# A change to a kernel

A Trainium2 kernel in raw Bass. Each change is traced through the code before it is run; then its result is given, and at the end why.

## The inputs

From the reference program:

~~~python
kernel_name = 'mk_vit_tower_postln_d4_tok_img768_r4_2fa9ba'
~~~

The reference program's inputs, by name, type and shape:

~~~text
x: float32 [64, 3, 96, 96]
L0_tok_W_proj: float32 [192, 768]
L0_tok_b_proj: float32 [192]
L0_attn_W_up: float32 [192, 576]
L0_attn_conv_w: float32 [288, 1, 4]
L0_attn_conv_b: float32 [288]
L0_attn_Wq: float32 [288, 288]
L0_attn_Wk: float32 [288, 288]
L0_attn_Wv: float32 [288, 288]
L0_attn_Wi: float32 [864, 8]
L0_attn_bi: float32 [8]
L0_attn_Wf: float32 [864, 8]
L0_attn_bf: float32 [8]
L0_attn_norm_w: float32 [288]
L0_attn_skip: float32 []
L0_attn_W_down: float32 [288, 192]
L0_ffn_w_in: float32 [1024, 192]
L0_ffn_g_in: float32 [192]
L0_ffn_w_out: float32 [192, 512]
L0_ffn_g_out: float32 [512]
L1_attn_w_qkv: float32 [576, 192]
L1_attn_b_qkv: float32 [576]
L1_attn_w_proj: float32 [192, 192]
L1_attn_b_proj: float32 [192]
L1_attn_projection: float32 [64, 16]
L1_ffn_ln1_g: float32 [192]
L1_ffn_ln1_b: float32 [192]
L1_ffn_qkv_w: float32 [192, 576]
L1_ffn_qkv_b: float32 [576]
L1_ffn_proj_w: float32 [192, 192]
L1_ffn_proj_b: float32 [192]
L1_ffn_ln2_g: float32 [192]
L1_ffn_ln2_b: float32 [192]
L1_ffn_gate_w: float32 [192, 8]
L1_ffn_w1: float32 [8, 192, 768]
L1_ffn_b1: float32 [8, 768]
L1_ffn_w2: float32 [8, 768, 192]
L1_ffn_b2: float32 [8, 192]
L2_attn_W_mem: float32 [192, 204]
L2_attn_conv_k: float32 [4, 1, 204]
L2_attn_W_q: float32 [192, 768]
L2_attn_theta_d_raw: float32 [1, 1, 12, 16, 4]
L2_attn_decay_slopes: float32 [12]
L2_attn_score_scale: float32 [12]
L2_attn_tanh_scale: float32 [12]
L2_attn_W_re: float32 [12, 16, 96]
L2_attn_W_im: float32 [12, 16, 96]
L2_attn_norm_scale: float32 [1, 1, 12, 16]
L2_attn_gate_W: float32 [192, 12]
L2_attn_gate_b: float32 [12]
L2_attn_skip_down_W: float32 [192, 48]
L2_attn_skip_up_W: float32 [48, 1152]
L2_attn_highway_scale: float32 [1, 1, 12, 1]
L2_attn_out_W: float32 [576, 192]
L2_ffn_gate_w: float32 [16, 192]
L2_ffn_shared_wg: float32 [2, 192, 768]
L2_ffn_shared_wu: float32 [2, 192, 768]
L2_ffn_shared_wd: float32 [2, 768, 192]
L2_ffn_wg: float32 [16, 192, 768]
L2_ffn_wu: float32 [16, 192, 768]
L2_ffn_wd: float32 [16, 768, 192]
L3_attn_w_in: float32 [576, 192]
L3_attn_w_out: float32 [192, 192]
L3_ffn_router_w: float32 [192, 8]
L3_ffn_wi: float32 [8, 192, 768]
L3_ffn_wo: float32 [8, 768, 192]
~~~

## The kernel

This version passes the check below. Parts that the changes do not touch are left out, as marked.

~~~python
from contextlib import ExitStack
import concourse.bass as bass
from concourse import mybir
F32 = mybir.dt.float32
BF16 = mybir.dt.bfloat16
ALU = mybir.AluOpType
ACT = mybir.ActivationFunctionType
AX = mybir.AxisListType.X
AXY = mybir.AxisListType.XY
D = 192
CH = 96
IMG = 36
T = 3 * IMG
NT = 22
G = 2
NP = NT // G
# ... lines 17 to 20 left out
BLOCK = 128
# ... lines 22 to 24 left out
WAY = 4
# ... lines 26 to 37 left out
    def then(self, ins, sem=None):
# ... lines 39 to 52 left out
        self.psum, self.bank, self.cst = cst.get("psum"), 0, cst
        self.own, self.before = [], cst.get("semaphores", [])
# ... lines 55 to 66 left out
        banks = self.psum[:, self.bank:self.bank + size // 512, :].rearrange("p a n -> p (a n)")
# ... lines 68 to 79 left out
    def sems(self, *names):
        return [self.sem(n) for n in names]
# ... lines 82 to 90 left out
    def __init__(self, nc, A, cst, plans, side=None):
        self.side = side
        self.nc, self.ctx, self.cst = nc, ExitStack(), cst
        self.A, self.plans = A, plans
# ... lines 95 to 136 left out
        self.st = S.sb("nst", [T, NT, 6])
# ... lines 138 to 140 left out
        self.done, self.var, self.root, self.inv = S.sems("n_done", "n_var", "n_root", "n_inv")
    def add(self, L, y, x=None):
        dve = L.eng
        L.then(dve.tensor_tensor(self.h[:, bass.ds(L.it * G, G), :], (x or self.hx)[:], y, ALU.add))
        L.end()
        for u in range(G):
            t = bass.ds(L.it * G + u, 1)
            ins = dve.bn_stats(self.st[:, t, :].rearrange("p a n -> p (a n)"), self.h[:, t, :].rearrange("p a n -> p (a n)"))
        ins.then_inc(self.done, 1)
# ... lines 150 to 178 left out
        ins = make(L.u)
# ... lines 180 to 190 left out
    def add(self, L, y, x=None):
        dve, u = L.eng, L.u
        t = bass.ds(L.it * G + u, 1)
        ht = self.h[:, t, :].rearrange("p a n -> p (a n)")
        L.then(dve.tensor_tensor(ht, ht if x is None else x[:, u, :], y, ALU.add))
        L.end()
        dve.bn_stats(self.st[:, t, :].rearrange("p a n -> p (a n)"), ht).then_inc(self.done, 1)
# ... lines 198 to 218 left out
        py = S.ps([128, 4, 512])
# ... lines 220 to 255 left out
def weights_mlstm(S, A):
    NH, DH, INNER, MC = 8, 36, 288, 3
    wup = S.sb("wup", [128, 2, 2 * MC * 128])
    wupT = S.sb("wupT", [CH, MC, D])
    wq = S.sb("wq", [128, MC, 512])
# ... lines 261 to 299 left out
def stage_mlstm(nc, A, h, cst):
    NH, DH, INNER, MC = 8, 36, 288, 3
    QS = DH ** -0.5
    ident = cst["ident"]
    with Stage(nc, "ml", cst) as S:
# ... lines 305 to 316 left out
        scale = S.sb("scale", [128, 2, MC, C])
# ... lines 318 to 332 left out
        bank = lambda b: S.psum[:, b, :]
# ... lines 334 to 339 left out
        def cols(u):
            return slice(u * T, u * T + T)
# ... lines 342 to 345 left out
        with nc.Block() as block:
# ... lines 347 to 352 left out
            def _(pool):
# ... lines 354 to 361 left out
                F = Chain(pool, s_fix)
# ... lines 363 to 650 left out
            def _(dve):
# ... lines 652 to 695 left out
                def weigh(p):
                    for u in range(G):
                        dve.wait_ge(p_s, 2 * p + u + 1)
                        for a in range(2):
                            dve.wait_ge(c_e, 4 * p + 2 * u + a + 1)
                            dve.scalar_tensor_tensor(cc[:, u, a], bank(4 * u + 2 + a)[0:T, 0:4 * T], QS, dd[:, u, a],
                                                     ALU.mult, ALU.mult).then_inc(c_c, 1)
# ... lines 703 to 740 left out
                def add(p):
                    dve.wait_ge(p_y, p + 1)
                    here = h[:, 2 * p:2 * p + 2, :]
                    dve.tensor_tensor(here, here, bank(5)[0:T, 0:G * D].rearrange("p (u n) -> p u n", u=G), ALU.add).then_inc(c_add, 1)
                    dve.wait_ge(c_add, p + 1)
                    for u in range(G):
                        rest.look(dve, 2 * p + u)
# ... lines 748 to 750 left out
                W = Chain(dve, s_mean)
# ... lines 752 to 816 left out
        self.bufs, self.bank, self.K = cst["ahead"]["bf"], S.psum[:, 7, :], None
        self.line, self.fixed, self.summed, self.total, self.scaled, self.rounded = S.sems(
            "b_line", "b_fixed", "b_summed", "b_total", "b_scaled", "b_rounded")
# ... lines 820 to 864 left out
def stage_bitffn(nc, A, h, cst):
    TOP = 127.0 / 1e-5
    ident, side, half = cst["ident"], cst["side"], cst["half"]
    with Stage(nc, "bf", cst) as S:
# ... lines 869 to 877 left out
        SUM, PEAK, RSTD, RW, STEP, INV, SCALE, DEQ = range(8)
        groups = ((0, 4), (4, 10), (10, NT))
        rest = Rest(S, h, ((0, 8), (8, 18), (18, NT)))
        bank = lambda b: S.psum[:, b, :]
# ... lines 882 to 1036 left out
                def power(t):
                    act.wait_ge(v_y, t + 1)
                    if t >= 2:
                        act.wait_ge(a_sq, t - 1)
                    act.activation(sq[:, t % 2], y[:, t // G % 2, t % G], ACT.Square, accum_out=second(SUM, t, t + 1)).then_inc(a_sq, 1)
# ... lines 1042 to 1083 left out
                def scales(of, a, b):
                    L.then(dve.scalar_tensor_tensor(of(SCALE, a, b), of(RSTD, a, b), TOP, of(INV, a, b), ALU.mult, ALU.min))
                    return dve.reciprocal(of(INV, a, b), of(SCALE, a, b))
# ... lines 1087 to 1122 left out
                def add(p):
                    dve.wait_ge(p_out, 2 * p + 2)
                    dve.wait_ge(g_dm, p + 1)
                    for t in (2 * p, 2 * p + 1):
                        dve.scalar_tensor_tensor(h[:, t, :], bank(7)[0:T, t % G * D:t % G * D + D], second(DEQ, t, t + 1), h[:, t, :],
                                                 ALU.mult, ALU.add).then_inc(v_add, 1)
                    for t in (2 * p, 2 * p + 1):
                        dve.wait_ge(v_add, t + 1)
                        rest.look(dve, t)
# ... lines 1132 to 1176 left out
    def __init__(self, S, h, groups, mv=None):
        self.h, self.groups, self.K = h, groups, None
        self.st = S.sb("rst", [T, NT, 6])
# ... lines 1180 to 1182 left out
        self.seen, self.var, self.root, self.line = S.sems("r_seen", "r_var", "r_root", "r_line")
    def look(self, dve, t):
        dve.bn_stats(self.st[:, t, :], self.h[:, t, :]).then_inc(self.seen, 1)
    def gather(self, dve, g):
        a, b = self.groups[g]
        if self.K is None:
            self.K = Chain(dve, self.line)
        dve.wait_ge(self.seen, b)
        for t in range(a, b):
            ins = dve.bn_aggr(self.mv[:, t, :], self.st[:, t, :])
        self.K.then(ins)
        dve.tensor_scalar(self.vt[:, 0, a:b], self.mv[:, a:b, 1], LN_EPS, None, ALU.add).then_inc(self.var, 1)
        dve.tensor_copy(self.var_out[:, a:b], self.mv[:, a:b, 1])
    def power(self, pool, g):
        a, b = self.groups[g]
        pool.wait_ge(self.var, g + 1)
        pool.tensor_tensor(self.r[:, a:b], self.vt[:, 0, a:b], self.half[0:T, 0:b - a], ALU.pow).then_inc(self.root, 1)
# ... lines 1200 to 1213 left out
def stage_performer(nc, A, h, cst):
    NH, DH, GR, M = 12, 16, 3, 64
    ident, same = cst["ident"], cst["same"]
    with Stage(nc, "pf", cst) as S:
# ... lines 1218 to 1231 left out
        bank = lambda b: S.psum[:, b, :]
        PO, PT, BX, BY, OY = 3, 4, 5, 6, 7
# ... lines 1234 to 1237 left out
        def cols(u):
            return slice(u * T, u * T + T)
# ... lines 1240 to 1249 left out
        with nc.Block() as block:
# ... lines 1251 to 1257 left out
            def _(pool):
# ... lines 1259 to 1262 left out
                F = Chain(pool, s_fix)
# ... lines 1264 to 1413 left out
            def _(act):
# ... lines 1415 to 1419 left out
                def projected(p):
# ... lines 1421 to 1423 left out
                    for i, (x, done) in enumerate(((q, c_q), (k_, c_k))):
                        for m, b in enumerate((BY, BX)):
                            act.activation(x[:, m, :], bank(b)[0:CH, i * C:i * C + C], ACT.Identity, bias=bq[:, 2 * i + m:2 * i + m + 1],
                                           scale=0.5).then_inc(done, 1)
# ... lines 1428 to 1459 left out
                for p in range(NP):
                    more = p + 1 < NP
# ... lines 1462 to 1470 left out
            def _(dve):
# ... lines 1472 to 1502 left out
                def add(p):
                    dve.wait_ge(p_y, p + 1)
                    dve.wait_ge(c_hb, p + 1)
                    here = h[:, 2 * p:2 * p + 2, :]
                    dve.tensor_tensor(here, here, bank(OY)[0:T, 0:2 * D].rearrange("p (u n) -> p u n", u=G), ALU.add).then_inc(c_y, 1)
                    dve.wait_ge(c_y, p + 1)
                    for u in range(G):
                        rest.look(dve, 2 * p + u)
# ... lines 1511 to 1537 left out
class Moments:
    def __init__(self, S, name, src, mv):
        self.src, self.mv = src, mv
        self.st = S.sb(name + "_st", [T, NT, 6])
        self.vt = S.sb(name + "_vt", [T, 2, NT])
        self.seen, self.var, self.root, self.ready = S.sems(*(f"{name}_{n}" for n in ("seen", "var", "root", "ready")))
    def look(self, dve, t):
        ins = dve.bn_stats(self.st[:, t, :], self.src[:, t, :])
        if t == NT - 1:
            ins.then_inc(self.seen, 1)
# ... lines 1548 to 1580 left out
def stage_attention(nc, A, h, cst):
    NH, DH, GR = 12, 16, 3
    ident, side = cst["ident"], cst["side"]
    kind, NX, TOP = "gelu", 8, 2
    NS = FULLS[kind] + HALVES[kind]
    gates, spots = cst["gates"], cst["spots"]
    rows = cst["xT"][0:T].rearrange("p a n -> p (a n)")[:, 0:NT * LAST].rearrange("p (t n) -> p t n", n=LAST)
    wg, iota, earlier, ones, upto, steps, gb = [cst[k] for k in ("wg" + kind, "iota", "earlier", "ones", "upto", "steps", "gb")]
    with Stage(nc, "at", cst) as S:
# ... lines 1590 to 1602 left out
        st, mv = S.sb("st", [T, NT, 6]), S.sb("mv", [T, NT, 2])
        var, rs = S.sb("var", [T, 2, NT]), S.sb("rs", [T, 2, NT])
# ... lines 1605 to 1623 left out
        bank = lambda b: S.psum[:, b, :]
        TR, PO, BX, BY, OY = 3, 4, 5, 6, 7
# ... lines 1626 to 1632 left out
        ASK, RANK, COUNT = 2 * D, 2 * D + G * NX, 2 * D + 2 * G * NX
        def cols(u):
            return slice(u * T, u * T + T)
# ... lines 1636 to 1641 left out
        with nc.Block(no_gpsimd_drain=True) as block:
# ... lines 1643 to 1657 left out
            def _(pool):
                F = Chain(pool, s_fix)
# ... lines 1660 to 1665 left out
                def power(p):
                    a, b = G * p, G * p + G
                    pool.wait_ge(r_var, p + 1)
                    pool.tensor_tensor(rs[:, 0, a:b], var[:, 0, a:b], cst["half"][0:T, 0:G], ALU.pow).then_inc(r_root, 1)
                    pool.wait_ge(r_root, 2 * p + 1)
                    pool.tensor_tensor(rs[:, 1, a:b], var[:, 1, a:b], rs[:, 0, a:b], ALU.mult).then_inc(r_root, 1)
# ... lines 1672 to 1691 left out
            def _(pe):
# ... lines 1693 to 1813 left out
                for p in range(NP):
                    more = p + 1 < NP
# ... lines 1816 to 1845 left out
            def _(act):
# ... lines 1847 to 1907 left out
                for p in range(NP):
                    more = p + 1 < NP
# ... lines 1910 to 1935 left out
            def _(dve):
# ... lines 1937 to 1961 left out
                def add(p):
                    dve.wait_ge(p_y, p + 1)
                    if 1 <= p <= NP:
                        dve.tensor_copy(lo[:, G * (p - 1):G * p], bank(OY)[0:T, ASK:ASK + G * NX].rearrange("p (t e) -> p t e", e=NX)
                                        ).then_inc(c_lo, 1)
                    if p >= 2:
                        a = G * (p - 2)
                        got = bank(OY)[0:T, RANK:RANK + G * NX].rearrange("p (t e) -> p t e", e=NX)
                        V.then(dve.tensor_tensor(prod[:, p % 2], chose[:, a:a + G], got.unsqueeze(2).broadcast_to([T, G, TOP, NX]), ALU.mult))
                    if p == NP + 1:
                        V.then(dve.tensor_scalar(nb[:, 0:1], bank(OY)[0:NX, COUNT:COUNT + 1], (HALF_BLOCK - 1) / 2, 1.0 / HALF_BLOCK,
                                                 ALU.add, ALU.mult))
                    if p >= NP:
                        dve.sem_inc(c_y, 1)
                        return
                    dve.tensor_tensor(side[:, 2 * p:2 * p + 2, :], h[:, 2 * p:2 * p + 2, :],
                                      bank(OY)[0:T, 0:2 * D].rearrange("p (u n) -> p u n", u=G), ALU.add).then_inc(c_y, 1)
                    dve.wait_ge(c_y, p + 1)
                    for t in range(G * p, G * p + G):
                        ins = dve.bn_stats(st[:, t, :], side[:, t, :])
                    V.then(ins)
                    for t in range(G * p, G * p + G):
                        ins = dve.bn_aggr(mv[:, t, :], st[:, t, :])
                    V.then(ins)
                    dve.tensor_scalar(var[:, 1, G * p:G * p + G], mv[:, G * p:G * p + G, 0], -1.0, None, ALU.mult)
                    dve.tensor_scalar(var[:, 0, G * p:G * p + G], mv[:, G * p:G * p + G, 1], LN_EPS, None, ALU.add).then_inc(r_var, 1)
# ... lines 1988 to 2100 left out
def lay_halves(kind, then, dve, cst, up, slot, past, room, own, odd, E):
    count, mine, owner, place = cst["count"], cst["mine"], cst["owner"], cst["place"]
    F, HV = FULLS[kind], HALVES[kind]
# ... lines 2104 to 2137 left out
def make_route(kind):
    E, TOP = {"gelu": (8, 2), "swiglu": (16, 2), "relu": (8, 1)}[kind]
    WIDE = 2 if kind == "gelu" else 4
    gelu = kind == "gelu"
    def stage_route(nc, A, h, cst):
        ident, side, mv, gates, xT, spots, owner, place, mine = [
            cst[k] for k in "ident side mv gates xT spots owner place mine".split()]
        rows = xT[0:T].rearrange("p a n -> p (a n)")[:, 0:NT * LAST].rearrange("p (t n) -> p t n", n=LAST) if gelu else cst["hw"]
        groups = [(t, min(t + WIDE, NT)) for t in range(0, NT, WIDE)]
        NG = len(groups)
        group_of = [t // WIDE for t in range(0, NT, G)]
        with Stage(nc, "rt_" + kind, cst) as S:
            wg, iota, before, ones, count, upto, steps, gb = [
# ... lines 2151 to 2180 left out
            with nc.Block(no_gpsimd_drain=True) as block:
# ... lines 2182 to 2193 left out
                def _(pe):
# ... lines 2195 to 2204 left out
                    def logits(p):
# ... lines 2206 to 2210 left out
                        for u in range(G):
                            o, cols = (2 * p + u - groups[g][0]) * E, slice(u * T, (u + 1) * T)
# ... lines 2213 to 2271 left out
                def _(dve):
# ... lines 2273 to 2339 left out
                    dve.tensor_copy(nbT[:], nb[:, 2:4].unsqueeze(2).broadcast_to([E, 2, 128])).then_inc(c_nb, 1)
# ... lines 2341 to 2351 left out
class Combine:
    def __init__(self, S, h, kind, groups):
        cst = S.cst
        self.h, self.groups, self.cst, self.K = h, groups, cst, None
        self.TOP, self.gates, self.half = 2, cst["gates"], cst["half"]
        first = spare_rows(kind)
        self.rows = cst["ys"][first:first + self.TOP * TOK].rearrange("(c n) d -> n c d", c=self.TOP)
        self.got = S.sb("got", [T, WAY, self.TOP, D])
        self.st, self.mv = S.sb("cst", [T, NT, 6]), S.sb("cmv", [T, NT, 2])
        self.vt, self.r = S.sb("cvt", [T, 2, NT]), S.sb("cr", [T, 2, NT])
        self.landed = cst["got"]
        counts = cst.setdefault("got_before", [0] * WAY)
        self.due = []
        for t in range(NT):
            counts[t % WAY] += 16 if own(t) == T else 32
            self.due.append(counts[t % WAY])
        self.added, self.seen, self.line, self.var, self.root, self.leveled = S.sems(
            "c_added", "c_seen", "c_line", "c_var", "c_root", "c_leveled")
    def fetch(self, sp, t):
        if t >= WAY:
            sp.wait_ge(self.added, self.TOP * (t - WAY + 1))
        n, got, landed = own(t), self.got[:, t % WAY], self.landed[t % WAY]
# ... lines 2374 to 2379 stand in the diff
            dve.scalar_tensor_tensor(self.h[:, t, :], self.got[:, t % WAY, c, :], self.gates[:, t, c:c + 1], self.h[:, t, :],
                                     ALU.mult, ALU.add).then_inc(self.added, 1)
            dve.wait_ge(self.added, self.TOP * t + c + 1)
        dve.bn_stats(self.st[:, t, :], self.h[:, t, :]).then_inc(self.seen, 1)
    def gather(self, dve, g):
        a, b = self.groups[g]
        if self.K is None:
            self.K = Chain(dve, self.line)
        dve.wait_ge(self.seen, b)
        for t in range(a, b):
            ins = dve.bn_aggr(self.mv[:, t, :], self.st[:, t, :])
        self.K.then(ins)
        dve.tensor_scalar(self.vt[:, 1, a:b], self.mv[:, a:b, 0], -1.0, None, ALU.mult)
        dve.tensor_scalar(self.vt[:, 0, a:b], self.mv[:, a:b, 1], LN_EPS, None, ALU.add).then_inc(self.var, 1)
# ... lines 2394 to 2397 left out
    def power(self, pool, g):
        a, b = self.groups[g]
        pool.wait_ge(self.var, g + 1)
        pool.tensor_tensor(self.r[:, 0, a:b], self.vt[:, 0, a:b], self.half[0:T, 0:b - a], ALU.pow).then_inc(self.root, 1)
        pool.wait_ge(self.root, 2 * g + 1)
        pool.tensor_tensor(self.r[:, 1, a:b], self.vt[:, 1, a:b], self.r[:, 0, a:b], ALU.mult).then_inc(self.root, 1)
    def level(self, act, g):
        act.wait_ge(self.root, 2 * g + 2)
        for t in range(*self.groups[g]):
            act.activation(self.h[:, t, :], self.h[:, t, :], ACT.Identity, bias=self.r[:, 1, t:t + 1],
                           scale=self.r[:, 0, t:t + 1]).then_inc(self.leveled, 1)
PAIRS = [(2 * p, 2 * p + 2) for p in range(NP)]
DEEP = 3
KEPT = 8
# ... lines 2412 to 2439 left out
def make_blocks(kind):
# ... lines 2441 to 2450 left out
    KY, KT = KEPT if last else 4, 2 * KEPT
# ... lines 2452 to 2458 left out
    def stage_blocks(nc, A, h, cst):
# ... lines 2460 to 2464 left out
        with Stage(nc, "bl_" + kind, cst) as S:
# ... lines 2466 to 2475 left out
            st = S.sb("st", [128, KEPT, 6])
# ... lines 2477 to 2481 left out
            banks = [S.ps([128, 2, 512]) for j in range(3)]
            dn, tp = S.ps([128, 2, 256]), S.ps([128, 2, 256])
            s_w = S.sems(*(f"w1{i}" for i in range(DEEP1)))
            s_x = S.sems(*(f"x{i}" for i in range(XR)))
            s_st, before = cst["stored"][0:KY], cst["stored_before"][0:KY]
            for x in range(KY):
                cst["stored_before"][x] += 16 * ((NB + KY - 1 - x) // KY)
            s_all, s_w2, p_T, c_T, s_up, c_h, p_h, s_hid, s_dn, c_y, c_line, c_var, g_root, c_z, c_to = S.sems(
# ... lines 2490 to 2496 left out
            with nc.Block(no_gpsimd_drain=True) as block:
# ... lines 2498 to 2538 left out
                def _(pool):
                    def power(n):
                        x = n % KEPT
                        pool.wait_ge(c_var, n + 1)
                        pool.tensor_tensor(rt[:, x:x + 1], vt[:, x:x + 1], cst["half"][:, 0:1], ALU.pow).then_inc(g_root, 1)
# ... lines 2544 to 2644 left out
                def _(act):
                    if tables:
                        tables.scalar(act)
                    for n, item in enumerate(items):
# ... lines 2649 to 2662 left out
                        else:
                            for i, pair in enumerate(TILES):
                                for side, m in enumerate(pair):
                                    for a, load in enumerate(item.loads):
                                        cols = slice(0, BLOCK) if item.full else half[a]
# ... lines 2668 to 2755 left out
def stage_halved(nc, A, h, cst):
# ... lines 2757 to 2771 left out
    with Stage(nc, "bl_" + kind, cst) as S:
# ... lines 2773 to 2783 left out
        banks = [S.ps([128, 2, 512]) for j in range(2)]
# ... lines 2785 to 2787 left out
        s_st, before = cst["stored"][0:KY], cst["stored_before"][0:KY]
        for x in range(KY):
            cst["stored_before"][x] += 16 * ((NB + KY - 1 - x) // KY)
        s_all, s_w2, p_T, c_T, s_up, s_silu, s_hid, p_h, c_h, s_dn, c_y, c_line, c_to = S.sems(
# ... lines 2792 to 3019 left out
def stage_shared(nc, A, h, cst):
    HID, KC = 768, 6
    N, W = SHARED, 2 * BLOCK
    NC = TOK // W
    E, TOP = 16, 2
    NS = FULLS["swiglu"] + HALVES["swiglu"]
    ident, xT = cst["ident"], cst["xT"]
    gates, spots, rows = cst["gates"], cst["spots"], cst["hw"]
    wg, iota, before, ones, upto, steps = [cst[k] for k in ("wgswiglu", "iota", "earlier", "ones", "upto", "steps")]
    with Stage(nc, "shared", cst) as S:
# ... lines 3030 to 3057 left out
        ASK, RANK = 192, 192
# ... lines 3059 to 3065 left out
        with nc.Block(no_gpsimd_drain=True) as block:
# ... lines 3067 to 3083 left out
            def _(pe):
# ... lines 3085 to 3092 left out
                def rise(n):
                    x, cols = n // NC, slice(n % NC * W, n % NC * W + W)
# ... lines 3095 to 3113 left out
                def logits(p, n):
                    for u in range(G):
                        cols = slice(p * C + u * T, p * C + u * T + T)
# ... lines 3117 to 3119 left out
                def ranks(p, n):
                    pe.wait_ge(c_m, p + 1)
                    got = spare(n, 1, T, RANK, RANK + 2 * E)
# ... lines 3123 to 3171 left out
            def _(dve):
# ... lines 3173 to 3182 left out
                def ranked(p, n):
                    a, b = 2 * p, 2 * p + 2
                    got = spare(n, 1, T, RANK, RANK + 2 * E).rearrange("p (t e) -> p t e", e=E)
                    K.then(dve.tensor_tensor(prod[:, a:b], chose[:, a:b], got.unsqueeze(2).broadcast_to([T, 2, TOP, E]), ALU.mult))
                def gather(n):
                    x, c = n // NC, n % NC
                    dve.wait_ge(s_dn, n + 1)
                    if n:
                        dve.wait_ge(s_acc, n)
                    if n < NP:
                        asked(n)
                    if 2 <= n < NP + 2:
                        ranked(n - 2, n)
                    if n == COUNT:
                        K.then(dve.tensor_scalar(nb[:, 0:1], spare(n, 0, E, ASK, ASK + 1), (HALF_BLOCK - 1) / 2, 1.0 / HALF_BLOCK, ALU.add, ALU.mult))
                    if n == BASES:
                        K.then(dve.tensor_copy(laid[:], spare(n, 0, 128, ASK, ASK + 4 * E)))
                    for u in range(G):
                        st = acc[:, c, u, :]
                        if x == 0:
                            ins = dve.tensor_scalar(st, dn[:, n % 2, u, 0:D], 1.0 / N, None, ALU.mult)
                        else:
                            ins = dve.scalar_tensor_tensor(st, dn[:, n % 2, u, 0:D], 1.0 / N, st, ALU.mult, ALU.add)
                    ins.then_inc(s_acc, 1)
# ... lines 3207 to 3274 left out
def tables_spectral(S, A):
    NH, M = 12, 4
    ta = S.sb("ta", [T, D, M])
    slope = S.sb("slope", [T, 2, NH])
    wint = S.sb("wint", [T, D, M])
    return (ta, slope, wint), [(ta[:].rearrange("p a b -> p (a b)"), bcast(A["sp_theta"], T)), (slope[:, 0, :], bcast(A["sp_slope"], T))]
def weights_spectral(S, A):
    NH, M, NM, ND = 12, 4, 204, 216
    F = D * M
# ... lines 3284 to 3286 left out
    wq = S.sb("wq", [128, 2, F])
# ... lines 3288 to 3296 left out
    theta = S.sb("theta", [T, D, M])
# ... lines 3298 to 3310 left out
def spectral_buffers(cst):
    (wm, ck, wj, wq, wsd, wy, hws, wo, tri, dist, ssc, tsc, nsc, theta, rt, ltw) = cst["ahead"]["sp"]
    ta, slope, wint = cst["ahead"]["tables"]
    return (wm, ck, wj, wq, wsd, wy, hws, wo, tri, ta, slope, dist, ssc, tsc, nsc, theta, wint, rt, ltw)
class SpectralWeights:
    STEPS = 15
    def __init__(self, S, cst):
        self.bufs, self.K = spectral_buffers(cst), None
        self.line, self.exp, self.made = S.sems("t_line", "t_exp", "t_made")
    def scalar(self, act):
        slope, wint = self.bufs[10], self.bufs[16]
        act.wait_ge(self.exp, 1)
        act.activation(wint[:], wint[:], ACT.Exp, scale=-1.0).then_inc(self.made, 1)
        act.activation(slope[:, 1, :], slope[:, 1, :], ACT.Exp, scale=-1.0).then_inc(self.made, 1)
        act.wait_ge(self.made, 2)
        act.activation(wint[:], wint[:], ACT.Ln, bias=1.0).then_inc(self.made, 1)
        act.activation(slope[:, 1, :], slope[:, 1, :], ACT.Ln, bias=1.0).then_inc(self.made, 1)
    def step(self, dve, i):
        NH, M, NM, LAT = 12, 4, 204, 48
        TH_MIN, TH_MAX = 0.001, 3.0
        (wm, ck, wj, wq, wsd, wy, hws, wo, tri, ta, slope, dist, ssc, tsc, nsc, theta, wint, rt, ltw) = self.bufs
# ... lines 3332 to 3379 left out
def stage_spectral(nc, A, h, cst):
    NH, DH, M, NM, ND = 12, 16, 4, 204, 216
    F = D * M
    HF = F // 2
    LAT = 48
    ident = cst["ident"]
    with Stage(nc, "sp", cst) as S:
        (wm, ck, wj, wq, wsd, wy, hws, wo, tri, ta, slope, dist, ssc, tsc, nsc, theta, wint, rt, ltw) = spectral_buffers(cst)
        hs = S.sb("hs", [128, 2, 4, 2, C])
        zs = S.sb("zs", [T, G, ND])
        th = S.sb("th", [T, G, D])
        gt = S.sb("gt", [T, 2, G, NH])
        kv = S.sb("kv", [T, G, D])
        kw = S.sb("kw", [T, G, F])
        phi = S.sb("phi", [T, G, F])
        cx = S.sb("cx", [T, G, 2, 400])
        sx = S.sb("sx", [T, G, F])
        qs = S.sb("qs", [T, G, 2, HF])
# ... lines 3398 to 3404 left out
        C_ = Combine(S, h, "gelu", PAIRS)
        bank = lambda b: S.psum[:, b, :]
        banks = lambda b: S.psum[0:T, b:b + 2, 0:HF]
        (s_fix, p_A, c_A, g_s, p_z, c_z, z_line, c_th, c_lp, c_pw, c_tanh, p_x, c_x,
         p_q, c_q, g_phi, g_kw, v_kv, c_abs, c_sin, c_cos, v_cx, p_cs, c_re, c_mul, c_cs, g_add, f_line, v_ov, p_oT, c_oT,
         p_yg, c_sg, p_yv, c_yv, p_y, c_y) = S.sems(
# ... lines 3411 to 3413 left out
        def cols(u):
            return slice(u * T, u * T + T)
# ... lines 3416 to 3421 left out
        with nc.Block() as block:
            @block.sync
            def _(sp):
                for t in range(WAY):
                    C_.fetch(sp, t)
                S.clear_before(sp)
                for t in range(WAY, NT):
                    C_.fetch(sp, t)
            @block.gpsimd
            def _(pool):
                F_ = Chain(pool, s_fix)
                def shifts(p):
                    pool.wait_ge(c_A, p + 1)
                    if p >= 2:
                        pool.wait_ge(p_z, p - 1)
                    hi = hs[:, p % 2].rearrange("p s k (g n) -> p s k g n", n=IMG)
# ... lines 3438 to 3457 stand in the diff
                            pool.wait_ge(c_mul, 4 * p + 2 * u + part + 1)
                            pool.tensor_tensor(pr[:, u, part, 0], pr[:, u, part, 0], pr[:, u, part, 1], op).then_inc(g_add, 1)
                for b in range(2):
                    hi = hs[:, b].rearrange("p s k (g n) -> p s k g n", n=IMG)
                    for s in range(1, 4):
                        ins = pool.memset(hi[:, s, :, :, 0:s], 0.0)
                F_.then(ins)
                C_.power(pool, 0)
# ... lines 3466 to 3486 stand in the diff
                def turn(p):
                    pe.wait_ge(C_.leveled, G * p + G)
                    if p:
                        pe.wait_ge(c_A, p)
                    for k in range(2):
                        for u in range(G):
                            o = k * C + u * T
                            ins = pe.transpose(bank(7)[:, o:o + T], h[:, 2 * p + u, 64 * k:64 * k + 128], ident[0:T, 0:T])
                    ins.then_inc(p_A, 1)
                def keys(p):
# ... lines 3497 to 3500 left out
                    for u in range(G):
                        for s in range(4):
                            w = NM if s else ND
                            pe.matmul(bank(u)[0:T, 0:w], x[:, s, u, cols(u)], wj[:, s, u, 0:w], start=(s == 0), stop=False,
                                      skip_group_check=True)
                    for s in range(4):
                        for u in range(G):
                            r, w = narrow(u), NM if s else ND
                            ins = pe.matmul(bank(u)[0:T, 0:w], x[r, s, 1 - u, cols(u)], wj[r, s, 1 - u, 0:w], start=False, stop=(s == 3),
                                            skip_group_check=True)
                    ins.then_inc(p_z, 1)
                def skips(p):
                    pe.wait_ge(c_A, p + 1)
# ... lines 3514 to 3516 left out
                        ins = pe.matmul(bank(1)[0:112, C:2 * C], wsd[:, k, :], hs[:, p % 2, 0, k, :], start=(k == 0), stop=(k == 1),
                                        skip_group_check=True)
                    ins.then_inc(p_x, 1)
                def queries(p):
                    if p:
                        pe.wait_ge(c_mul, 4 * p)
# ... lines 3523 to 3534 stand in the diff
                def running(p):
                    for u in range(G):
                        pe.wait_ge(v_cx, G * p + u + 1)
                        pe.wait_ge(c_pw, p + 1)
                        pe.wait_ge(c_q, G * p + 2)
                        pe.wait_ge(c_x, p + 1)
                        if p:
                            pe.wait_ge(c_sg, 3 * p)
                            pe.wait_ge(c_oT, 2 * G * p)
                        if u and p:
                            pe.wait_ge(c_yv, 3 * p)
                        if u and p + 1 < NP:
                            pe.wait_ge(c_A, p + 2)
                        pe.matmul(bank(4 * u)[0:T, 0:HF + NH], tri[:], cx[:, u, 0, 0:HF + NH], start=True, stop=True)
                        pe.matmul(bank(4 * u + 1)[0:T, 0:HF], tri[:], cx[:, u, 1, 0:HF], start=True, stop=True)
                        for r in range(2):
                            ins = pe.matmul(bank(4 * u + 2 + r)[0:T, 0:HF], tri[:], sx[:, u, r * HF:(r + 1) * HF], start=True, stop=True)
                        ins.then_inc(p_cs, 1)
                def turn_back(p):
                    pe.wait_ge(v_ov, p + 1)
                    pe.wait_ge(c_mul, 4 * p + 4)
                    if p + 1 < NP:
# ... lines 3557 to 3563 stand in the diff
                    for g in range(6):
                        n = 112 if g % 2 == 0 else 128
# ... lines 3566 to 3568 left out
                            ins.then_inc(done, 1)
                def gates(p):
# ... lines 3571 to 3577 stand in the diff
                def values(p):
                    if p + 1 < NP:
                        pe.wait_ge(c_q, G * (p + 1) + 2)
                    mixed(p, 0, 4, p_yv)
                def output(p):
                    pe.wait_ge(c_yv, 3 * p + 3)
                    for u in range(G):
                        for g in range(6):
                            ins = pe.matmul(bank(2)[0:T, u * D:u * D + D], yv[:, g, cols(u)], wo[:, g, :], start=(g == 0), stop=(g == 5))
# ... lines 3587 to 3592 left out
                for p in range(NP):
                    more = p + 1 < NP
# ... lines 3595 to 3610 left out
            def _(act):
                def turned(p):
# ... lines 3613 to 3615 left out
                    act.copy(hs[:, p % 2, 0], bank(7)[:, 0:2 * C].rearrange("p (k n) -> p k n", k=2)).then_inc(c_A, 1)
                def keys(p):
                    act.wait_ge(p_z, p + 1)
                    if p:
                        act.wait_ge(v_kv, p)
                    act.copy(zs[:], S.psum[0:T, 0:G, 0:ND]).then_inc(c_z, 1)
                def weights(p):
# ... lines 3623 to 3625 left out
                    act.activation(cx[:, :, 0, HF:HF + NH], zs[:, :, D:NM], ACT.Exp).then_inc(c_pw, 1)
                    act.activation(gt[:, p % 2], zs[:, :, NM:ND], ACT.Tanh, scale=0.5)
                    act.activation(th[:], th[:], ACT.Tanh).then_inc(c_tanh, 1)
                def skips(p):
# ... lines 3630 to 3632 left out
                    for r, g in ((64, 0), (0, 1)):
                        ins = act.copy(zz[r:r + LAT, p % 2, g::2, :], bank(1)[r:r + LAT, C:2 * C].unsqueeze(1).broadcast_to([LAT, 3, C]))
                    ins.then_inc(c_x, 1)
                def queries(p, u):
# ... lines 3637 to 3643 stand in the diff
                        act.wait_ge(p_cs, G * p)
                    act.activation(sx[:, u], phi[:, u], ACT.Sin).then_inc(c_sin, 1)
                    act.activation(phi[:, u], phi[:, u], ACT.Abs).then_inc(c_abs, 1)
                    act.wait_ge(c_abs, G * p + u + 1)
                    act.activation(rotated(u), halves(phi[:, u]), ACT.Sin, scale=-1.0, bias=dist[:, 1:2]).then_inc(c_cos, 1)
                def turned_back(p):
                    act.wait_ge(p_oT, p + 1)
# ... lines 3651 to 3657 stand in the diff
                        if p:
                            act.wait_ge(c_yv, 3 * (p - 1) + i + 1)
                        act.activation(sg[:, 2 * i:2 * i + 2], bank(1 + i)[0:112, 0:2 * C].rearrange("p (g n) -> p g n", g=2),
                                       ACT.Silu).then_inc(c_sg, 1)
                act.preload_act_table_set("exp_and_others")
                C_.level(act, 0)
                turned(0)
                act.wait_ge(s_fix, 2)
                C_.level(act, 1)
# ... lines 3667 to 3672 left out
                queries(0, 0)
                rotations(0, 1)
                queries(0, 1)
                C_.level(act, 2)
                for p in range(NP):
                    more = p + 1 < NP
                    if more:
                        act.preload_act_table_set("exp_and_others")
                        keys(p + 1)
                        skips(p + 1)
                        weights(p + 1)
                        act.preload_act_table_set("silu_and_others")
                    turned_back(p)
                    if more:
# ... lines 3687 to 3693 left out
                    if p + 3 < NP:
                        C_.level(act, p + 3)
            @block.vector
            def _(dve):
# ... lines 3698 to 3700 left out
                def per_head(x):
                    return x.unsqueeze(1).unsqueeze(3).broadcast_to([T, G, NH, DH])
                def keys(p):
                    dve.wait_ge(c_z, p + 1)
                    if p:
                        dve.wait_ge(c_tanh, p)
                        dve.wait_ge(g_phi, G * p)
                    dve.tensor_tensor(by_head(th[:]), by_head(zs[:, :, 0:D]), per_head(tsc[:]), ALU.mult)
                    Z.then(dve.tensor_scalar(zs[:, :, D:NM], zs[:, :, D:NM], -20.0, 20.0, ALU.max, ALU.min))
                    dve.tensor_tensor(zs[:, :, D:ND], zs[:, :, D:ND], ltw[:].unsqueeze(1).broadcast_to([T, G, 2 * NH]), ALU.add).then_inc(c_lp, 1)
                def weighted(p):
                    dve.wait_ge(c_pw, p + 1)
                    if p:
# ... lines 3714 to 3719 stand in the diff
                    dve.wait_ge(c_sin, G * p + u + 1)
                    dve.tensor_tensor(rotated(u), rotated(u), halves(kw[:, u]), ALU.mult)
                    dve.tensor_tensor(sx[:, u], sx[:, u], kw[:, u], ALU.mult).then_inc(v_cx, 1)
                def products(p, u):
                    dve.wait_ge(p_cs, G * p + u + 1)
                    dve.wait_ge(c_q, G * p + u + 1)
                    if p:
                        dve.wait_ge(v_ov, p)
                    re, im = banks(4 * u), banks(4 * u + 2)
                    q = lambda r: qs[:, u, r].unsqueeze(1).broadcast_to([T, 2, HF])
                    dve.tensor_scalar(den[:, u], bank(4 * u)[0:T, HF:HF + NH], 1e-4, None, ALU.max)
# ... lines 3731 to 3741 left out
                def scaled(p):
                    g = gt[:, p % 2]
                    dve.wait_ge(c_tanh, p + 1)
                    N.then(dve.reciprocal(den[:], den[:]))
                    N.then(dve.scalar_tensor_tensor(den[:], g, 1.0, den[:], ALU.add, ALU.mult))
                    dve.tensor_tensor(ov[:].rearrange("p u h r n -> p u h (r n)"), ov[:].rearrange("p u h r n -> p u h (r n)"),
                                      den[:].unsqueeze(3).broadcast_to([T, G, NH, 2 * DH]), ALU.mult).then_inc(v_ov, 1)
# ... lines 3749 to 3756 left out
                def settle(g):
                    dve.wait_ge(rest.root, g + 1)
                    for t in range(*rest.groups[g]):
                        rest.level(dve, t)
                def add(p):
                    dve.wait_ge(p_y, p + 1)
                    here = h[:, 2 * p:2 * p + 2, :]
                    dve.tensor_tensor(here, here, bank(2)[0:T, 0:G * D].rearrange("p (u n) -> p u n", u=G), ALU.add).then_inc(c_y, 1)
                    dve.wait_ge(c_y, p + 1)
                    for u in range(G):
                        rest.look(dve, 2 * p + u)
                C_.take(dve, 0)
# ... lines 3769 to 3774 stand in the diff
                for p in range(NP):
                    more = p + 1 < NP
                    products(p, 0)
                    products(p, 1)
                    collect(p, 0)
                    N.then(collect(p, 1))
                    scaled(p)
# ... lines 3782 to 3803 stand in the diff
                settle(2)
def weights_quantised(S, A):
    wi = S.sb("wi", [CH, 2, 3 * D])
# ... lines 3807 to 3816 left out
class QuantisedWeights:
    LOOK, TURN, SPREAD, SCALE = 28, 30, 32, 34
    SPOT = 256
    def __init__(self, S, cst):
        (self.wi, self.wo, _, self.pm, self.ones, self.top, self.diag, self.sc, self.rc) = cst["ahead"]["qa"]
        self.ident, self.K = cst["ident"], None
        self.filled, self.looked, self.found, self.line = S.sems("w_filled", "w_looked", "w_found", "w_line")
# ... lines 3824 to 3853 left out
def stage_quantised(nc, A, h, cst):
    NH, DH, GR, HT = 12, 16, 3, NT * T
    ident, side = cst["ident"], cst["side"]
    hT = cst["xT"][0:CH]
    with Stage(nc, "qa", cst) as S:
# ... lines 3859 to 3886 left out
        C_ = Combine(S, h, "swiglu", PAIRS)
        bank = lambda b: S.psum[:, b, :]
        (s_w, s_fix, s_line, s_max, p_mx, v_top, p_all, s_ready, s_tm, p_A, c_A, p_q, c_q, p_k, c_k, p_v, c_v, a_z, c_z, g_line, g_v, p_s, c_s,
         c_int, v_mx, g_sub, c_exp, v_sum, v_rp, p_vb, c_vb0, c_vb1, g_p0, g_p1, a_r, p_t, c_t0, c_t1, p_o, c_o, a_h, g_h,
         a_c, c_cT, p_y, c_y, a_y, v_y, g_r, s_st, a_root, a_n, a_q, c_b, p_T, v_h, v_nr) = S.sems(
# ... lines 3892 to 3910 left out
        with nc.Block() as block:
# ... lines 3912 to 4092 left out
            def _(act):
# ... lines 4094 to 4108 left out
                def seen(t):
# ... lines 4110 to 4207 left out
            def _(dve):
                L = Chain(dve, s_line)
                def scales(i, n, count=1, least=1e-8, b=5):
                    dve.wait_ge(p_mx, n)
                    L.then(dve.tensor_reduce(top[0:count, :], bank(b)[0:count, 0:128], AX, ALU.max))
                    dve.tensor_scalar(diag[0:count, 0:count], ident[0:count, 0:count], top[0:count, :], None, ALU.mult).then_inc(v_top, 1)
                    dve.wait_ge(p_all, n)
                    L.then(dve.tensor_scalar(sc[:, i:i + count], bank(7)[:, 448:448 + count], least, 1.0 / 127, ALU.max, ALU.mult))
                    L.then(dve.reciprocal(rc[:, i:i + count], sc[:, i:i + count]))
# ... lines 4217 to 4280 left out
                def add(p):
                    dve.wait_ge(c_b, p + 1)
                    dve.scalar_tensor_tensor(tiles(h, p), back[:, p].rearrange("p (u n) -> p u n", u=G),
                                             sc[0:T, R_:R_ + 1], tiles(h, p), ALU.mult, ALU.add).then_inc(v_h, 1)
                    dve.wait_ge(v_h, p + 1)
                    for u in range(G):
                        rest.look(dve, G * p + u)
# ... lines 4288 to 4439 left out
def tower(nc, A, out, h_in=None):
    cst = {}
    with Stage(nc, "tower", cst) as S:
# ... lines 4443 to 4448 left out
        cst["psum"] = S.ctx.enter_context(nc.psum_tensor("psum", [128, 8, 512], F32))
# ... lines 4450 to 4460 left out
        cst["gates"] = S.sb("gates", [T, NT, 2])
# ... lines 4462 to 4469 left out
        cst["got"] = S.sems(*(f"got{i}" for i in range(WAY)))
# ... lines 4471 to 4502 left out
    A = {}
# ... lines 4504 to 4683 left out
    A = {k: nc.dram_tensor("in_" + k, v.shape, F32, kind="ExternalInput").ap() for k, v in arrays.items()}
# ... lines 4685 to 4689 left out
~~~

## The check

Each version is built for the chip and then run in the instruction-level simulator with its race detector on. The run must end, and the outputs must be finite and agree with the reference within bounds. A version can fail by a data race, a semaphore race, a deadlock, NaN or inf, wrong values, a read of memory that it has not written, or a refusal by the build. The simulator fills memory that was never written with NaN and refuses most reads of bytes that still belong to an earlier tile. The race detector takes semaphore waits and drains, with what follows from them, as order. Queue order serves between TensorE's matmuls and transposes, except in the row-tile case below; on another engine it does not order a compute instruction's write after an earlier compute instruction's read, whatever the distance. It also counts as data races, when nothing orders them, two engines on one PSUM bank and 32-partition quadrant, reads included; two matmuls from different row tiles of one tiling mode into one bank and quadrant; and two Pool instructions in which different Q7 cores both read or both write the same 16 partitions, the cores being counted from each operand's start partition. A wait on an engine's compute instruction covers its earlier compute instructions. Most reads of SBUF or PSUM bytes last written under another tensor's name are refused, padding included.

## Change 1, to the kernel above

~~~diff
--- before.py
+++ after.py
@@ -2374,6 +2374,15 @@
         sp.dma_start(got[0:n], self.rows[t * T:t * T + n]).then_inc(landed, 16)
         if n < T:
             sp.dma_start(got[n:T], self.rows[(t - 1) * T + n:t * T]).then_inc(landed, 16)
+    def mix(self, pool, t):
+        pool.wait_ge(self.landed[t % WAY], self.due[t])
+        for c in range(self.TOP):
+            pool.scalar_tensor_tensor(self.h[:, t, :], self.got[:, t % WAY, c, :], self.gates[:, t, c:c + 1], self.h[:, t, :],
+                                      ALU.mult, ALU.add).then_inc(self.added, 1)
+            pool.wait_ge(self.added, self.TOP * t + c + 1)
+    def look(self, dve, t):
+        dve.wait_ge(self.added, self.TOP * (t + 1))
+        dve.bn_stats(self.st[:, t, :], self.h[:, t, :]).then_inc(self.seen, 1)
     def add(self, dve, t):
         dve.wait_ge(self.landed[t % WAY], self.due[t])
         for c in range(self.TOP):
@@ -3438,20 +3447,6 @@
                     for s in range(1, 4):
                         ins = pool.tensor_copy(hi[:, s, :, :, s:], hi[:, 0, :, :, 0:IMG - s])
                     ins.then_inc(g_s, 1)
-                def angles(p):
-                    for u in range(G):
-                        pool.wait_ge(c_tanh, p + 1)
-                        if p:
-                            pool.wait_ge(c_cos, G * (p - 1) + u + 1)
-                        pool.tensor_tensor(phi[:, u].rearrange("p (a b) -> p a b", b=M), theta[:],
-                                           th[:, u].unsqueeze(2).broadcast_to([T, D, M]), ALU.mult).then_inc(g_phi, 1)
-                def scales(p):
-                    pool.wait_ge(v_kv, p + 1)
-                    for u in range(G):
-                        if p:
-                            pool.wait_ge(v_cx, G * (p - 1) + u + 1)
-                        pool.tensor_tensor(kw[:, u].rearrange("p (a b) -> p a b", b=M), wint[:],
-                                           kv[:, u].unsqueeze(2).broadcast_to([T, D, M]), ALU.mult).then_inc(g_kw, 1)
                 def sums(p):
                     for u in range(G):
                         for part, op in enumerate((ALU.add, ALU.subtract)):
@@ -3466,21 +3461,20 @@
                 shifts(0)
                 F_.then(pool.memset(zz[:], 0.0))
                 C_.power(pool, 1)
-                angles(0)
-                scales(0)
                 C_.power(pool, 2)
                 shifts(1)
                 for p in range(NP):
+                    if p + 3 < NP:
+                        pool.wait_ge(v_cx, G * p + G)
+                        for t in range(G * (p + 3), G * (p + 4)):
+                            C_.mix(pool, t)
                     sums(p)
                     if p in (5, 10):
                         rest.power(pool, p // 5 - 1)
-                    if p + 1 < NP:
-                        angles(p + 1)
-                        scales(p + 1)
+                    if p + 3 < NP:
+                        C_.power(pool, p + 3)
                     if p + 2 < NP:
                         shifts(p + 2)
-                    if p + 3 < NP:
-                        C_.power(pool, p + 3)
                 rest.power(pool, 2)
             @block.tensor
             def _(pe):
@@ -3523,12 +3517,12 @@
                     x = hs[:, p % 2, 0]
                     for u in range(G):
                         for r in range(2):
-                            pe.matmul(bank(3 + 2 * u + r)[0:T, 0:HF], x[:, u, cols(u)], wq[:, u, r * HF:(r + 1) * HF],
+                            pe.matmul(bank(4 + 2 * u + r)[0:T, 0:HF], x[:, u, cols(u)], wq[:, u, r * HF:(r + 1) * HF],
                                       start=True, stop=False, skip_group_check=True)
                     for r in range(2):
                         for u in range(G):
                             n = narrow(u)
-                            ins = pe.matmul(bank(3 + 2 * u + r)[0:T, 0:HF], x[n, 1 - u, cols(u)], wq[n, 1 - u, r * HF:(r + 1) * HF],
+                            ins = pe.matmul(bank(4 + 2 * u + r)[0:T, 0:HF], x[n, 1 - u, cols(u)], wq[n, 1 - u, r * HF:(r + 1) * HF],
                                             start=False, stop=True, skip_group_check=True)
                             if r:
                                 ins.then_inc(p_q, 1)
@@ -3557,7 +3551,7 @@
                         pe.wait_ge(c_z, p + 2)
                     for u in range(G):
                         for i in range(3):
-                            ins = pe.transpose(bank((7, 0)[u])[:, i * T:i * T + T],
+                            ins = pe.transpose(bank((3, 0)[u])[:, i * T:i * T + T],
                                                ov[:, u, 4 * i:4 * i + 4].rearrange("p h r n -> p (h r n)"), ident[0:T, 0:T])
                     ins.then_inc(p_oT, 1)
                 def mixed(p, v, b0, done):
@@ -3571,7 +3565,6 @@
                     pe.wait_ge(c_oT, 2 * G * (p + 1))
                     if p + 1 < NP:
                         pe.wait_ge(c_x, p + 2)
-                        pe.wait_ge(c_q, G * (p + 1) + 1)
                     if p:
                         pe.wait_ge(c_y, p)
                     mixed(p, 1, 1, p_yg)
@@ -3637,7 +3630,7 @@
                     act.wait_ge(p_q, G * p + u + 1)
                     if p:
                         act.wait_ge(c_mul, 4 * (p - 1) + 2 * u + 2)
-                    act.copy(qs[:, u], banks(3 + 2 * u)).then_inc(c_q, 1)
+                    act.copy(qs[:, u], banks(4 + 2 * u)).then_inc(c_q, 1)
                 def rotations(p, u):
                     act.wait_ge(g_phi, G * p + u + 1)
                     if p:
@@ -3651,7 +3644,7 @@
                     for u in range(G):
                         for r, g in ((0, 0), (64, 1)):
                             act.copy(zz[r:r + 64, p % 2, g::2, cols(u)],
-                                     bank((7, 0)[u])[r:r + 64, 0:3 * T].rearrange("p (i n) -> p i n", n=T)).then_inc(c_oT, 1)
+                                     bank((3, 0)[u])[r:r + 64, 0:3 * T].rearrange("p (i n) -> p i n", n=T)).then_inc(c_oT, 1)
                 def silu(p):
                     for i in range(3):
                         act.wait_ge(p_yg, 3 * p + i + 1)
@@ -3714,6 +3707,18 @@
                         dve.wait_ge(g_kw, G * p)
                     dve.tensor_tensor(by_head(kv[:]), by_head(zs[:, :, 0:D]),
                                       cx[:, :, 0, HF:HF + NH].unsqueeze(3).broadcast_to([T, G, NH, DH]), ALU.mult).then_inc(v_kv, 1)
+                def angles(p, u):
+                    dve.wait_ge(c_tanh, p + 1)
+                    if p:
+                        dve.wait_ge(c_cos, G * (p - 1) + u + 1)
+                    dve.tensor_tensor(phi[:, u].rearrange("p (a b) -> p a b", b=M), theta[:],
+                                      th[:, u].unsqueeze(2).broadcast_to([T, D, M]), ALU.mult).then_inc(g_phi, 1)
+                def scales(p, u):
+                    dve.wait_ge(v_kv, p + 1)
+                    if p:
+                        dve.wait_ge(v_cx, G * (p - 1) + u + 1)
+                    dve.tensor_tensor(kw[:, u].rearrange("p (a b) -> p a b", b=M), wint[:],
+                                      kv[:, u].unsqueeze(2).broadcast_to([T, D, M]), ALU.mult).then_inc(g_kw, 1)
                 def rotations(p, u):
                     dve.wait_ge(g_kw, G * p + u + 1)
                     dve.wait_ge(c_cos, G * p + u + 1)
@@ -3769,6 +3774,9 @@
                 C_.take(dve, 1)
                 keys(0)
                 weighted(0)
+                for u in range(G):
+                    angles(0, u)
+                    scales(0, u)
                 C_.take(dve, 2)
                 rotations(0, 0)
                 rotations(0, 1)
@@ -3782,22 +3790,23 @@
                     if more:
                         keys(p + 1)
                         weighted(p + 1)
+                        for u in range(G):
+                            angles(p + 1, u)
+                            scales(p + 1, u)
                     if p:
                         add(p - 1)
                     if p in (4, 9):
                         rest.gather(dve, p // 5)
                     if p == 6:
                         settle(0)
+                    if p + 3 < NP:
+                        for t in range(G * (p + 3), G * (p + 4)):
+                            C_.look(dve, t)
+                        C_.gather(dve, p + 3)
                     if more:
                         rotations(p + 1, 0)
-                    if p + 3 < NP:
-                        C_.add(dve, G * (p + 3))
-                    if more:
                         rotations(p + 1, 1)
                     gated(p)
-                    if p + 3 < NP:
-                        C_.add(dve, G * (p + 3) + 1)
-                        C_.gather(dve, p + 3)
                 settle(1)
                 add(NP - 1)
                 rest.gather(dve, 2)
~~~

### Trace

**Step 1. The hunks.**
- `Combine` gains `mix` (Pool, two `scalar_tensor_tensor` per tile into `h`, incrementing `added`) and `look` (DVE, `bn_stats` into `st`, incrementing `seen`).
- Pool loses `angles` and `scales`. Its loop gains `wait_ge(v_cx, G*p+G)` and two `mix` calls before `sums(p)`. `C_.power(p+3)` moves ahead of `shifts(p+2)`.
- PE `queries` moves from banks 3-6 to banks 4-7.
- `turn_back` moves from banks (7, 0) to (3, 0).
- `gates` drops its `c_q` wait.
- ACT `queries` and `turned_back` follow to the new banks.
- DVE gains `angles(p,u)` and `scales(p,u)` after `weighted`. `C_.add` for t ≥ 6 becomes `C_.look`.

**Step 2. Does `added` stay single-valued with two incrementing engines?** DVE adds t = 0..5 through `C_.take(0..2)`, two increments each, up to 12. Pool's first `mix` is t = 6, after `pool.wait_ge(v_cx, 2)`. The second `v_cx` increment comes from DVE `rotations(0,1)`, issued after `C_.take(dve, 2)`, whose adds each wait for their own count. So `added` stands at 12 before Pool's first increment. Pool then waits for 13 and 14 (t = 6), then 15 and 16 (t = 7). At p = 7, tiles 20 and 21 end at 44. DVE `look(6)` waits for 14 and `look(21)` for 44. No DVE increment comes after 12. The count has one order.

**Step 3. Can `got` be overwritten early?** `fetch(10)` writes slot 2, last read by `mix(6)`, and waits for `added >= 2*(10-4+1) = 14`, which is both increments of t = 6. `fetch(6)` waits for 6, after t = 0..2, and covers slot 2's former reader. `mix` waits on `self.landed[t % WAY]` at `self.due[t]`, the same wait as in the old add. Slots are safe in both directions.

**Step 4. `h` across engines.** Both Pool instructions of one tile read and write the same 108 partitions, so each Q7 core keeps to its own share. The second instruction follows `pool.wait_ge(self.added, ...)`. `look` waits for `TOP*(t+1)` before `bn_stats`. ACT's `level` follows root, root follows `var`, and `var` follows `gather`, which waits for `seen >= b`. For p = 0, tiles 6 and 7 give `seen` 8 = b of group 3. `rest` and `add(p-1)` touch only older tiles. The order holds.

**Step 5. Operand legality of `pool.scalar_tensor_tensor`.** The operands `got`, `gates` and `h` are all SBUF, and the scalar is `[T,1]`. No PSUM is involved, so the GPSIMD ban on PSUM does not apply. The Trainium skill does not say whether this opcode is accepted on Pool with a pointer scalar. That remains open as a risk, and no printed line shows it used there.

**Step 6. The moved `angles`.** In iteration p, DVE runs `keys(p+1)`, `weighted(p+1)`, `angles(p+1,0)`. `keys(p+1)` waits for `g_phi >= 2p+2`, met by DVE's own `angles(p,*)` one iteration earlier. For p = 0, `keys(1)` needs 2 and the prologue gives 2. `angles(1,u)` waits for `c_tanh >= 2`. ACT posts that in `weights(1)`, before `turned_back(0)`, after DVE's `c_lp` from `keys(1)`. It also waits for `c_cos >= u+1`, which covers ACT's last read of `phi[:, u]`. ACT's `rotations` waits for `g_phi >= G*p+u+1`, so the new write precedes its read.

**Step 7. The moved `scales`.** `scales(1,0)` waits for `v_kv >= 2`, posted by `weighted(1)`, and for `v_cx >= 1`, the reader of the old `kw[:, 0]`. `weighted(1)` waits for `g_kw >= 2` before rewriting `kv`, met by the prologue. DVE `rotations` waits for `g_kw >= G*p+u+1`. On its own queue, DVE needs semaphores for a read after a write, and each is present. The last pass, p = 9, uses index 10: waits for `c_tanh` 11 and `v_kv` 11. At p = 10 `more` is false.

**Step 8. Is there a cycle?** Pool at p waits for `v_cx` 2p+2. DVE reaches that in iteration p-1 (the prologue for p = 0). DVE's `look(2p+6)` in iteration p needs only Pool's `mix` at the top of p. DMA for t = 2p+7 waits for `added` 4p+8, complete through t = 2p+3. Pool then does `sums(p)` on `c_mul`, which DVE's products supply before `look`. `C_.power(p+3)` waits for `var` p+4 from `gather(p+3)`, which needs nothing further from Pool. `shifts(p+2)` follows and no longer stands before power. At p = 5, `rest.power(0)` waits on the gather DVE issued at p = 4. No cycle appears.

**Step 9. Bank 3.** `running(p)` with u = 0 writes banks 0-3. `turn_back(p)` writes bank 3 after `pe.wait_ge(c_mul, 4*p + 4)`, so DVE's reads are over. The previous SiLU read of bank 3 is covered by `running(p)`'s `c_sg >= 3*p`. `gates(p)` writes banks 1-3 after `c_oT >= 2*G*(p+1)`, covering ACT's four copies per pair out of banks 3 and 0. With queries gone from bank 3, the deleted `c_q` wait has no bank left to guard. `running(p+1)` waits for `c_sg` 3(p+1) and `c_oT` 4(p+1).

**Step 10. Banks 4-7 against `running` and `values`.** `queries(p+1)` waits for `c_mul >= 4*(p+1)`: DVE has finished `running(p)`'s banks 4-7. `running(p+1)` waits for `c_q >= 2(p+1)+2`. `values(p)` writes banks 4-6 after the same `c_q` count. Closed.

**Step 11. Bank 7 against `turn`.** This sharing is new: `turn` writes bank 7, and `queries` u = 1, r = 1 now does too. For `queries(p+1)` after `turn(p+1)`, `running(p)` has `pe.wait_ge(c_A, p + 2)`, so ACT has copied the transposes out. For `turn(p+2)` after `queries(p+1)`, `turn` itself waits only for `leveled` and `c_A`. If it comes after `values(p)`, the line `pe.wait_ge(c_q, G * (p + 1) + 2)` covers ACT's copy. If it stands between `gates(p)` and `values(p)`, nothing printed does. The PE loop's body is left out.

**Step 12. The prologue of the same bank.** `running(0)` needs `c_A` 2, so ACT's `turned(1)` must lie in the omitted lines before `queries(0, 0)`. PE must therefore issue `turn(1)` before `queries(0)`, with ACT's copy finished between them. `queries(0)` has no `c_A` 2 wait of its own. A PE wait on `c_z` ahead of `queries(0)` would cover it if ACT issues `turned(1)` before `keys(0)`. Those lines are also left out, so neither a failure nor closure can be claimed.

**Step 13. Weighing.** Every semaphore chain that is printed closes, including both producers of `added`. Two things are open: Pool's acceptance of `scalar_tensor_tensor`, and the order around bank 7, which would fail as a data race. The riskiest new access is `queries` writing bank 7. The printed closers are `running`'s `c_A >= p + 2` before it and `values`' `c_q` wait after it. The forecast is a pass, with a bank 7 race as the main alternative.

Verdict before the run: it passes the check (chance of passing: 62 in 100).

### Result

The version was refused by the build.

~~~text
ValueError: I-15399: Engine Pool is invalid for TensorScalarPtr instruction. Must be DVE. A scalar_tensor_tensor runs only on the Vector engine (DVE), and the compiler refuses the program. Use nc.vector.scalar_tensor_tensor
  line 4448, in run_part: stage(nc, A, h, cst)
  line 3439, in stage_spectral: @block.gpsimd
  line 3470, in _: C_.mix(pool, t)
  line 2380, in mix: pool.scalar_tensor_tensor(self.h[:, t, :], self.got[:, t % WAY, c, :], self.gates[:, t, c:c + 1], self.h[:, t, :],
~~~

## Trying a fix

Step 5 left this open: the message, I-15399, refuses `scalar_tensor_tensor` on Pool, called from change 1's `mix` at line 2380. Pool's `tensor_tensor` is used elsewhere. Multiplying `got` by broadcast `gates`, chaining through `F_`, then adding into `h` keeps the mixing on Pool and two `added` counts per tile.

~~~diff
--- before.py
+++ after.py
@@ -2375,9 +2375,10 @@
         if n < T:
             sp.dma_start(got[n:T], self.rows[(t - 1) * T + n:t * T]).then_inc(landed, 16)
-    def mix(self, pool, t):
+    def mix(self, pool, t, line):
         pool.wait_ge(self.landed[t % WAY], self.due[t])
+        got = self.got[:, t % WAY]
+        line.then(pool.tensor_tensor(got, got, self.gates[:, t, :].unsqueeze(2).broadcast_to([T, self.TOP, D]), ALU.mult))
         for c in range(self.TOP):
-            pool.scalar_tensor_tensor(self.h[:, t, :], self.got[:, t % WAY, c, :], self.gates[:, t, c:c + 1], self.h[:, t, :],
-                                      ALU.mult, ALU.add).then_inc(self.added, 1)
+            pool.tensor_tensor(self.h[:, t, :], self.h[:, t, :], got[:, c, :], ALU.add).then_inc(self.added, 1)
             pool.wait_ge(self.added, self.TOP * t + c + 1)
     def look(self, dve, t):
@@ -3468,5 +3469,5 @@
                         pool.wait_ge(v_cx, G * p + G)
                         for t in range(G * (p + 3), G * (p + 4)):
-                            C_.mix(pool, t)
+                            C_.mix(pool, t, F_)
                     sums(p)
                     if p in (5, 10):
~~~

Every Pool instruction in `mix` is now a `tensor_tensor` on SBUF, from partition 0. `F_` orders the product before the adds, and `fetch` still waits for the last add before refilling the slot. The extra `s_fix` counts follow those already awaited. The main risk is the bank 7 order of steps 11 and 12, which the refusal hid and which rests on left-out lines. Chance of passing: 66 in 100.

The patched version failed with a data race.

~~~text
PsumBankConflict: PSUM bank conflict (core 0): Activation READ(psum) and the earlier PE WRITE(psum) both use PSUM bank 7, partitions 0-31, and nothing orders them: the earlier instruction is PE instruction #4633 and engine Activation is only synchronized with PE instructions through #4629. Two engines may not access one 2048-byte PSUM bank within the same 32-partition quadrant at the same time, reads included and whether or not their bytes overlap (here partitions 0-107 on PE and 0-127 on Activation): the bank is one single-ported RAM per partition and the hardware does not arbitrate. On trn2 the NEFF runs to completion and NRT reports TRAINIUM_NC_ERROR_TYPE_PSUM_COLLISION (NRT_EXEC_COMPLETED_WITH_ERR, code 1004), a colliding read can return corrupted data and a colliding Activation or DVE write is mostly dropped; measured for every pairing of a PE write, an Activation read or write and a DVE read or write in one block, clean across quadrants and across banks. Order the two with a semaphore wait, or put them on different banks. (neuron-cc's scheduler fences such pairs, in a pass conc
~~~

### A second try, on top of the first

The build now accepts `mix`, so the first fault is gone; the race steps 11 and 12 left open now shows. Activation's read on partitions 0-127 fits `turned`, and PE's write on 0-107 fits `queries`, moved to bank 7 by change 1. #4633 is four past #4629, as the fourth matmul of `queries(0)` would be directly after `turn(1)`, likely the left-out order. `queries(0)` waits for nothing, so it can write before `turned(1)` copies; it needs `c_A` 2. Later calls inherit that from `running`, and a wait there on the next turn could deadlock. The reverse slip is at `turn(p)`, p >= 2: it can overwrite bank 7 before the copy of `queries(p-1)`, whose last count is `c_q` 2p. It needs that wait.

~~~diff
--- before.py
+++ after.py
@@ -3484,4 +3484,6 @@
                     if p:
                         pe.wait_ge(c_A, p)
+                    if p > 1:
+                        pe.wait_ge(c_q, G * p)
                     for k in range(2):
                         for u in range(G):
@@ -3514,4 +3516,6 @@
                     ins.then_inc(p_x, 1)
                 def queries(p):
+                    if p == 0:
+                        pe.wait_ge(c_A, 2)
                     if p:
                         pe.wait_ge(c_mul, 4 * p)
~~~

The `c_A` wait puts the copy by `turned(1)` before the first queries, and the `c_q` wait puts the query copies before the next turn, so bank 7 is ordered both ways. The new risk is a deadlock if the left-out Activation lines need a PE result issued after either wait before they post the awaited count. Another race hidden behind the first one is also possible. Chance of passing: 68 in 100.

The patched version passed the check.

The run confirms that the two patches together pass the check; the patched version was not run on a chip. The tries cure the faults: mixing stays on Pool, at one more Pool instruction per tile. No run tested the two waits apart, so the need for `pe.wait_ge(c_q, G * p)` is not proven. The second cause and both waits rest partly on a guess at left-out lines.

## Why change 1 failed

The engine rule comes from the build's message: this opcode is for the Vector engine alone. Before the change the multiply-add stood in `Combine.add`, issued through `dve`, and that engine protected it.

The second fault has its own rule, from the Trainium skill's page on PSUM: two engines may not access one bank and 32-partition quadrant at the same time, so a semaphore wait has to order them. Before the change `queries` used banks 3 to 6, clear of the bank that `turn` fills, and needed no such wait.

On a chip. The build refuses this version, so no program exists and nothing reaches a chip.

The trace in hindsight. Step 5 stops short of the deciding point. It quotes `pool.scalar_tensor_tensor`, finds SBUF operands and a `[T,1]` scalar, and leaves engine acceptance "as a risk". Step 13 then forecasts a pass over that open point. Legal memory was checked; a legal engine was not established. The printed code gave a hint: every other printed `scalar_tensor_tensor` is issued through `dve`, while the printed Pool arithmetic is `tensor_tensor`, beside copies and memsets. That pattern proves nothing by itself; the builder's engine rule does.

Steps 2 to 4 count with a `mix` that cannot be built as written. The first patch keeps two counts of `added` per tile, so the counts of Steps 2 and 3 carry over to it.

Steps 11 and 12 named a possible bank 7 race, and Step 13 kept it as the main alternative. Step 13 also names `running`'s `c_A >= p + 2` as the closer before the write of `queries`. That wait stands before `queries(p + 1)` only; no `running` comes before `queries(0)`, so it does not close the first one. The first try's run showed a race in that bank, which the refusal had hidden. The patched version orders the bank with `pe.wait_ge(c_A, 2)` in `queries(0)` and `pe.wait_ge(c_q, G * p)` in `turn`. A bank whose protection rests on left-out lines is an open risk, and weighs against a forecast of a pass.

To carry over. When a change moves an instruction to another engine, check that this engine accepts that opcode before tracing semaphores. `scalar_tensor_tensor` is refused on Pool even with every operand in SBUF. When it also moves a write to another PSUM bank, find what orders that write, directly or through other waits, both after the earlier accesses and before the later ones of every other engine in the same bank and 32-partition quadrant, the prologue included.
